# A change to a kernel

A Trainium2 kernel in raw Bass for eight cores. Each change is traced through the code before it is run; then its result is given, and at the end why.

## The inputs

The reference program's inputs, by name, type and shape, before any split over the cores:

~~~text
x: float32 [32, 64, 256]
ctx_512: float32 [32, 64, 64]
L0_attn_q_w: float32 [256, 256]
L0_attn_q_b: float32 [256]
L0_attn_k_w: float32 [256, 256]
L0_attn_k_b: float32 [256]
L0_attn_v_w: float32 [256, 256]
L0_attn_v_b: float32 [256]
L0_attn_o_w: float32 [256, 256]
L0_attn_o_b: float32 [256]
L0_xattn_q_norm_w: float32 [256]
L0_xattn_k_norm_w: float32 [64]
L0_xattn_w_out: float32 [256, 256]
L0_ffn_Wq: float32 [256, 256]
L0_ffn_Wk: float32 [256, 256]
L0_ffn_Wv: float32 [256, 256]
L0_ffn_Wo: float32 [256, 256]
L0_ffn_w_ln1: float32 [256]
L0_ffn_w_ln2: float32 [256]
L0_ffn_Wr: float32 [8, 256]
L0_ffn_Wg: float32 [8, 512, 256]
L0_ffn_Wu: float32 [8, 512, 256]
L0_ffn_Wd: float32 [8, 256, 512]
L1_attn_w_qkv: float32 [384, 256]
L1_attn_b_qkv: float32 [384]
L1_attn_w_out: float32 [256, 256]
L1_attn_b_out: float32 [256]
L1_xattn_Wq: float32 [2048, 256]
L1_xattn_w_kc_q: float32 [16, 128, 192]
L1_xattn_w_kc_kv: float32 [16, 128, 64]
L1_xattn_W_qr: float32 [16, 192, 64]
L1_xattn_W_kr: float32 [16, 64, 64]
L1_xattn_Wo: float32 [256, 2048]
L1_ffn_weight_up: float32 [1024, 256]
L1_ffn_weight_down: float32 [256, 1024]
L1_ffn_norm_weight: float32 [256]
L1_ffn_gamma: float32 [256]
~~~

## The kernel

This version passes the check below. Parts that the changes do not touch are left out, as marked.

~~~python
from collections import namedtuple
from contextlib import ExitStack
import math
import numpy as np
import concourse.bass as bass
from concourse import mybir
ALU = mybir.AluOpType
ACT = mybir.ActivationFunctionType
AX = mybir.AxisListType
F32 = mybir.dt.float32
BF16 = mybir.dt.bfloat16
F32R = mybir.dt.float32r
U32 = mybir.dt.uint32
CORES = 8
B, S, D = 32 // CORES, 64, 256
DC = 64
P = 128
PAIRS = B // 2
TOK = B * S
KC = D // P
E, I = 8, 512
GT = min(512, TOK)
H1, QC, KV = 16, 192, 64
QH = QC // 2
# ... lines 25 to 51 left out
def shape_tables():
# ... lines 53 to 57 left out
    sin, cos = rope_tables(S, 16, False)
    sign = np.where(np.arange(16) < 8, -1.0, 1.0)
    out["cos16"], out["sin16"] = np.tile(cos, (2, 1)), np.tile(sin * sign, (2, 1))
    out["mask_g4"] = (r[:, None] % 64) // 16 == np.arange(4)
# ... lines 62 to 68 stand in the diff
    out["cos64"], out["sin64"] = np.tile(cos, (2, 1)), np.tile(sin * sign, (2, 1))
    fold = [(0, 0), (1, 0), (1, 1), (2, 1)]
    out["mask_fold"] = np.stack([(t * P + r) // QH == 2 * p + h for t, p in fold for h in range(2)], 1)
# ... lines 72 to 79 left out
    def __init__(self, sem, base=0):
        self.sem, self.base = sem, base
def pipelined(eng, groups, per, stages):
    deepest = max(lag for _, lag in stages)
    for unit in range(groups * per + deepest):
        for stage, lag in stages:
            if 0 <= unit - lag < groups * per:
                stage((unit - lag) // per, (unit - lag) % per)
def wait_done(eng, sem, unit, times=1):
    eng.wait_ge(sem.sem, sem.base + (unit + 1) * times)
def wait_freed(eng, sem, unit, back, times=1):
    if isinstance(unit, int) and unit < back:
        return
    eng.wait_ge(sem.sem, sem.base + (unit + 1 - back) * times)
def least(value, limit):
    return min(value, limit) if isinstance(value, int) else value
def decoder(nc, dram, out):
    with ExitStack() as ctx:
        def sbuf(name, shape, dt=F32):
            return ctx.enter_context(nc.sbuf_tensor(name, shape, dt))
        def signals_of(prefix, names):
            return {n: Signal(ctx.enter_context(nc.semaphore(f"{prefix}_{n}"))) for n in names.split()}
# ... lines 102 to 107 left out
        with nc.sbuf_tensor("XT_r", [P, KC, TOK], F32R) as XT_r:
# ... lines 109 to 111 left out
        with nc.sbuf_tensor("big_r", [P, 16384], F32R) as big_r, nc.sbuf_tensor("mid_r", [P, 12288], F32R) as mid_r:
            with nc.sbuf_tensor("work_r", [P, 9792], F32R) as work_r:
                pass
        big = sbuf("big", [P, 16384])
        mid = sbuf("mid", [P, 12288])
# ... lines 117 to 126 left out
        ps = ctx.enter_context(nc.psum_tensor("ps", [P, 8, 512], F32))
        T, SM = part(tables, TABLES), part(small, SMALL)
# ... lines 129 to 131 left out
        x_parts = big_r[:, 11008:11008 + 2 * KC * TOK].rearrange("p (n k t) -> p n k t", n=2, k=KC)
# ... lines 133 to 139 left out
        kbd = wk.kbd.rearrange("p (b n) -> p b n", b=2)
        vbd = wk.vbd.rearrange("p (b n) -> p b n", b=2)
# ... lines 142 to 146 left out
        xe = wk.xe.rearrange("p (b k t) -> p b k t", b=2, k=KC)
# ... lines 148 to 152 left out
        def stat_cols(slot, j, n=1):
            return stat[:, slot * 64 + j:slot * 64 + j + n]
        def dve_add_residual(L, i, slot, unit, pair, acc, out_ready, acc_times=1):
# ... lines 156 to 182 left out
        def dve_norm_rms(L, unit, slot, to):
            wait_done(nc.vector, L.s.rstd, unit)
            nc.vector.tensor_scalar(to, xn[:, slot].rearrange("p (a c) -> p a c", a=2), stat_cols(slot, 8), stat_cols(slot, 25),
                                    ALU.subtract, ALU.mult).then_inc(L.s.xo.sem, 1)
        def pool_store_x(L, unit, slot, pair):
            wait_done(nc.gpsimd, L.s.y, unit)
            nc.gpsimd.tensor_tensor(X[:, pair, :], X[:, pair, :], xn[:, slot], ALU.add).then_inc(L.s.x_stored.sem, 1)
# ... lines 190 to 193 left out
        def dve_mean_square(L, unit, slot):
            wait_done(nc.vector, L.s.ss, unit)
            nc.vector.tensor_scalar(stat_cols(slot, 13), stat_cols(slot, 12), 1.0 / D, L.rms, ALU.mult,
                                    ALU.add).then_inc(L.s.ms.sem, 1)
        def pool_rms(L, unit, slot):
            wait_done(nc.gpsimd, L.s.ms, unit)
            nc.gpsimd.tensor_tensor(stat_cols(slot, 14), stat_cols(slot, 13), T.negsq, ALU.pow).then_inc(L.s.rr.sem, 1)
# ... lines 201 to 208 stand in the diff
                wait_freed(nc.tensor, L.s.xe, unit, 1)
# ... lines 210 to 243 stand in the diff
        def wait_sublayer(eng, L):
            eng.wait_ge(L.s.x_stored.sem, L.s.x_stored.base + PAIRS)
            if L.transposes:
                wait_done(eng, L.s.xt_stored if L.router else L.s.xe, PAIRS - 1)
# ... lines 248 to 278 left out
        def lin_pe():
# ... lines 280 to 283 left out
            def project(i, k):
# ... lines 285 to 363 left out
        def lin_dve():
# ... lines 365 to 386 left out
            def keep_heads(i, k):
# ... lines 388 to 391 left out
                for b in range(2):
                    ins = dve.tensor_tensor(kvz[:, k, 2 * b:2 * b + 2, :], ps[:, 4 + b, 0:272].rearrange("p (h n) -> p h n", h=2),
                                            mask, ALU.mult)
                ins.then_inc(s.kvz_masked.sem, 1)
            def divide(i, k):
# ... lines 397 to 406 left out
                for h in range(2):
                    rec = lin_rec[:, k, 8 * h:8 * h + 8, None].broadcast_to([P, 8, 16])
                    ins = dve.tensor_tensor(an[:, k, h * P:(h + 1) * P].rearrange("p (n e) -> p n e", n=8),
# ... lines 410 to 426 left out
        def soft(kind, drop, **k):
# ... lines 428 to 435 left out
            if kind == "self0":
                signals["y"] = Signal(soft_sems["own_y"].sem)
# ... lines 438 to 444 stand in the diff
        QUANT = "xw amax gam inv_gam q1 q2 part down own_y"
        def only(names):
            return " ".join(n for n in counted if n not in names.split())
        cross = soft("cross", QUANT + " xn ss ms rr summed k xt_stored x_high qk_psum v_psum xb avT1 routed lg", scale=0.25, rms=1e-5, next_eps=1e-5, xt_scale=SM.ln1, masked=True, v_ahead=None)
# ... lines 449 to 451 left out
        latent = soft("latent", "xn avt x_high rope xq kbd qk_psum v_psum xb ss ms rr xo routed lg xtr xe xt_stored " + QUANT, scale=1.0,
                      next_eps=1e-6, v_ahead=None, transposes=False)
        ffn = soft("ffn", only("xw amax gam inv_gam q1 q2 xo xtr xe scored exped pt0 pt1 ptc0 ptc1 part down o y stats aggr "
                               "eps rstd xn x_stored"), transposes=False)
        qry = named(**signals_of("qry", "q mult add t out"), high=Signal(lin.s.ex.sem, PAIRS), low=Signal(lin.s.qk.sem, PAIRS))
# ... lines 457 to 461 left out
        x_high = sbuf("x_high", [P, KC, TOK], F32R)
        latent_k = sbuf("latent_k", [P, PAIRS, P])
        qts = sbuf("qts", [P, H1 // 2, TOK])
# ... lines 465 to 468 left out
        def score_banks(L, u):
            second = {"cross": ps[:, 5:8:2, :], "self0": ps[:, 6:8, :], "latent": ps[:, 5:8:2, :]}
            return second[L.kind] if u and L.kind in second else ps[:, 0:2, :]
# ... lines 472 to 497 left out
        key_turn = sems("key_turn", "copied cross_psum cross_copied")
# ... lines 499 to 511 left out
        def spread_cross_keys_pool():
            nc.gpsimd.wait_ge(key_turn.cross_copied.sem, 1)
            for p in range(PAIRS):
                dst = kbd[:, p, 0:512].rearrange("p (b g t) -> p b g t", b=2, g=4)
                keys = kT[:, p, 0].rearrange("p (b t) -> p b t", b=2)[:, :, None, :].broadcast_to([P, 2, 4, 64])
                nc.gpsimd.tensor_tensor(dst, keys, T.mask_g4[:, None, :, None].broadcast_to([P, 2, 4, 64]), ALU.mult).then_inc(cross.s.kbd.sem, 1)
        def cross_values_act():
# ... lines 519 to 521 left out
            for p in range(PAIRS):
                for b in range(2):
                    for x in range(2):
                        dst = head_values(cross, p)[64 * x:64 * x + 64, b, :, 16 * x:16 * x + 16]
                        src = ctx_tok[64 * b:64 * b + 64, p, :].rearrange("p (g x d) -> p g x d", g=2, x=2)[:, :, x, :]
                        ins = act.activation(dst, src, ACT.Copy)
# ... lines 528 to 538 left out
        def latent_keys_act():
            nc.scalar.wait_ge(latent.s.qk_t.sem, latent.s.qk_t.base + 1)
            nc.scalar.activation(latent_k[:, :, :], ps[:, 7, 256:512].rearrange("p (b t) -> p b t", b=2), ACT.Copy).then_inc(key_turn.copied.sem, 1)
        def latent_values_act():
            act, s = nc.scalar, latent.s
            act.wait_ge(s.zero.sem, s.zero.base + 1)
            act.wait_ge(fold.kv.sem, 4)
            for p in range(PAIRS):
                for b in range(2):
                    for x in range(2):
                        ins = act.activation(vbd[64 * x:64 * x + 64, p, b * P + 64 * x:b * P + 64 * x + 64],
                                             ctx_tok[64 * b:64 * b + 64, p, :], ACT.Copy)
                ins.then_inc(s.vbd.sem, 1)
        def keep_warm(bank, n):
            for _ in range(n):
                nc.tensor.matmul(ps[:, bank, :], ident_bf[:, :], causal[:, :], start=True, stop=True)
        def soft_pe(L):
            s, pe = L.s, nc.tensor
            def project(i, k):
                u, us, p, slot, a = at(L, i, k)
# ... lines 559 to 564 stand in the diff
                        mm = pe.transpose(ps[:, 6, m * P:(m + 1) * P], xq[:, slot, m * P:(m + 1) * P], T.ident)
# ... lines 566 to 571 stand in the diff
                wq, wkk, nk = (early.f_q, early.f_k, 2) if L.kind == "self0" else (l1a_w.a_q, l1a_w.a_k, 1)
                for w, n, bank, at0 in ((wq, 2, q_bank(L, p), 0), (wkk, nk, k_bank(L, p), 256)):
                    for m in range(n):
                        for kc in range(KC):
# ... lines 576 to 578 left out
            def project_values(i, k):
# ... lines 580 to 585 left out
                wait_freed(pe, s.vbd, p, 1)
                wait_freed(pe, s.xe, p, L.v_ahead + 1)
                if L.router:
                    wait_freed(pe, s.lg, p, L.v_ahead + 2)
                if L.kind == "self1":
                    pe.wait_ge(key_turn.copied.sem, 1)
                for kc in range(KC):
                    mm = pe.matmul(ps[:, 7 if L.kind == "self1" else 5, 256:256 + nv], XT[:, kc, p * P:(p + 1) * P], wv[:, kc * nv:(kc + 1) * nv],
                                   start=kc == 0, stop=kc == 1)
                mm.then_inc(s.v_psum.sem, 1)
# ... lines 596 to 608 stand in the diff
                    for c in range(2):
                        pe.matmul(score_banks(L, u)[:, c, :], ident_bf[:, :], causal[:, :], start=True, stop=True)
                for b in range(2):
                    rb = slice(64 * b, 64 * b + 64)
                    for c in range(2):
                        rc = slice(64 * c, 64 * c + 64)
# ... lines 615 to 624 stand in the diff
                                mm = pe.matmul(score_banks(L, u)[rb, c, a * 256:(a + 1) * 256], qT[rc, slot, a, rb],
                                               kbd[rc, slot, n * 256:(n + 1) * 256], start=False, stop=True,
                                               skip_group_check=True)
                mm.then_inc(s.scored.sem, 1)
            def turn(i, k):
# ... lines 630 to 636 left out
                for half, copied, full in ((0, s.ptc0, s.pt0), (1, s.ptc1, s.pt1)):
                    wait_freed(pe, copied, u, 1)
# ... lines 639 to 659 left out
            def values(i, k):
# ... lines 661 to 667 left out
                for n in range(8):
# ... lines 669 to 672 left out
                    for b in range(2):
                        rb = slice(64 * b, 64 * b + 64)
# ... lines 675 to 677 left out
            def turn_heads(i, k):
                u, us, p, slot, a_unit = at(L, i, k)
                if L.kind != "self1":
                    wait_done(pe, s.subbed, PAIRS - 1)
# ... lines 682 to 689 left out
            def project_out(i, k):
# ... lines 691 to 693 left out
                if L.kind == "latent":
                    if p:
                        wait_freed(pe, s.y, p, 1)
# ... lines 697 to 702 stand in the diff
                    wait_done(pe, s.subbed, PAIRS - 1)
                pairs = {"cross": [(avT[:, us, a], early.x_o, a) for a in range(2)],
# ... lines 705 to 708 left out
                    rhs = o_parts[:, at0[0], at0[1]] if w is None else w[:, at0 * D:(at0 + 1) * D]
                    mm = pe.matmul(ps[:, 7, 0:D], lhs, rhs, start=n == 0, stop=n == len(pairs) - 1)
# ... lines 711 to 718 stand in the diff
            if L.kind == "latent":
                run(pe, L, [(turn, g.turn), (scores, g.scores), (project_out, g.out), (latent_values, g.turn)])
                return
            stages = [(scores, g.scores)] + ([(project, g.project)] if L.kind == "self1" else []) + ([(project_values, g.values_in)] if L.kind != "cross" else [])
            stages += [(turn, g.turn)] + (fold_stage(fold_pe, 0) if L.kind == "self1" else []) + [(turn_heads, g.out)]
            stages += [(values, g.turn), (project_out, g.out)]
            stages += [(turn_x, g.turn_x)] + (fold_stage(fold_pe, 1) if L.kind == "self1" else [(project, g.project)])
            run(pe, L, stages)
        def soft_act(L):
# ... lines 728 to 735 stand in the diff
                    return
                wait_done(act, s.qk_t if L.kind == "cross" else s.qk_psum, p)
                wait_freed(act, s.scored, p, 2, L.upp)
                if L.kind in ("cross", "self0"):
                    act.activation(qT[:, slot], ps[:, q_bank(L, p), 0:256].rearrange("p (a t) -> p a t", a=2),
                                   ACT.Copy).then_inc(s.q.sem, 1)
                else:
                    for m in range(2):
                        ins = act.activation(qT[:, slot, m], ps[:, 6, m * P:(m + 1) * P], ACT.Identity, bias=SM.l1_qb[:, m:m + 1])
                    ins.then_inc(s.q.sem, 1)
                    wait_freed(act, s.kbd, p, 2)
                    act.activation(kT[:, slot, 0], ps[:, 6, 256:384], ACT.Identity, bias=SM.l1_kb).then_inc(s.k.sem, 1)
            def spread_v(i, k):
# ... lines 749 to 755 left out
                for b in range(2):
                    rb = slice(64 * b, 64 * b + 64)
                    for x in range(2):
                        rx = slice(64 * x, 64 * x + 64)
                        dst = head_values(L, slot)[rx, b, :, 16 * x:16 * x + 16].rearrange("p (c a g) d -> p c a g d", c=2, a=2)
                        src = ps[rb, 5, 256:512].rearrange("p (a c g x d) -> p a c g x d", a=2, c=2, g=2, x=2)
                        for c in range(2):
                            ins = act.activation(dst[:, c], src[:, :, c, :, x, :], ACT.Copy)
# ... lines 764 to 779 left out
            def copy_av(i, k):
                u, us, p, slot, a = at(L, i, k)
                if L.kind == "latent":
                    wait_freed(act, s.o, p, 1)
                    act.wait_ge(s.av.sem, s.av.base + 2 * u + 1)
                    act.activation(c_parts[:, 0, 0:4], ps[:, 4, :].rearrange("p (n t) -> p n t", n=4), ACT.Copy).then_inc(s.avT.sem, 1)
                    wait_done(act, s.av, u, 2)
                    act.activation(c_parts[:, 0, 4:8], ps[:, 6, :].rearrange("p (n t) -> p n t", n=4), ACT.Copy).then_inc(s.avT1.sem, 1)
# ... lines 788 to 794 left out
                act.activation(avT[:, us, 0:wide // P], ps[:, bank, 0:wide].rearrange("p (a t) -> p a t", t=P), ACT.Copy).then_inc(s.avT.sem, 1)
# ... lines 796 to 800 left out
            stages += [(copy_pt, g.turn)] + (fold_stage(fold_act, 0) if L.kind == "self1" else [])
            stages += [(copy_av, g.out)] if L.kind != "latent" else []
            stages += [(square, g.out + 1)] if not L.norm else []
# ... lines 804 to 821 stand in the diff
        def soft_dve(L):
            s, dve = L.s, nc.vector
            def bank(u):
                return score_banks(L, u).rearrange("p c (n t) -> p c n t", t=64)
            def top(i, k):
                u, us, p, slot, a = at(L, i, k)
                wait_done(dve, s.scored, u)
                dve.tensor_reduce(scores_max[:, us].rearrange("p (c n) -> p c n", c=2), bank(u), AX.X, ALU.max).then_inc(s.maxed.sem, 1)
            def below_top(i, k):
# ... lines 831 to 833 left out
                dve.tensor_tensor(sd[:, us].rearrange("p (c n t) -> p c n t", c=2, t=64), bank(u),
                                  scores_max[:, us].rearrange("p (c n) -> p c n", c=2)[:, :, :, None].broadcast_to([P, 2, 8, 64]), ALU.subtract).then_inc(s.subbed.sem, 1)
            def inverse_sum(i, k):
                u, us, p, slot, a = at(L, i, k)
                wait_done(dve, s.exped, u)
                dve.tensor_reduce(scores_sum[:, us], sd[:, us].rearrange("p (n t) -> p n t", t=64), AX.X,
                                  ALU.add).then_inc(s.summed.sem, 1)
# ... lines 841 to 846 left out
            def divide_heads(i, k):
# ... lines 848 to 855 left out
                dst = head_out[:, us, 0:16 * d].rearrange("p (m x d) -> p m x d", x=2, d=d)
                dve.tensor_tensor(dst, out_heads[:, :, 0:2 * d].rearrange("p m (x d) -> p m x d", x=2),
                                  inv[:, :, :, None].broadcast_to([P, 8, 2, d]), ALU.mult).then_inc(s.normed.sem, 1)
            def rotate_q(i, k):
# ... lines 860 to 872 left out
                for m in range(2):
                    ins = dve.tensor_tensor(xq[:, slot, m * P:(m + 1) * P].rearrange("p (c g d) -> p c g d", c=2, g=4),
                                            by_tile(xr)[:, m], by_tile(part2)[:, m], ALU.add)
                ins.then_inc(s.xq.sem, 1)
            def spread_k(i, k):
# ... lines 878 to 880 left out
                for m in range(2):
                    dst = kbd[:, slot, m * 512:(m + 1) * 512].rearrange("p (b g t) -> p b g t", b=2, g=4)
# ... lines 883 to 888 stand in the diff
                wait_freed(dve, s.av, u, 1, 2 if L.kind == "latent" else 1)
                dve.tensor_copy(pT[:, 4:8], ps[:, 3, :].rearrange("p (n t) -> p n t", n=4)).then_inc(s.ptc1.sem, 1)
            def spread_v(i, k):
# ... lines 892 to 897 left out
                for b in range(2):
                    rb = slice(64 * b, 64 * b + 64)
                    for x in range(2):
                        rx = slice(64 * x, 64 * x + 64)
                        dst = head_values(L, slot)[rx, b, :, 8 * x:8 * x + 8]
                        src = ps[rb, 7, 256:320].rearrange("p (g x d) -> p g x d", g=4, x=2)[:, :, x, :]
                        bias = SM.l1_vb[rb].rearrange("p (g x d) -> p g x d", g=4, x=2)[:, :, x, :]
                        ins = dve.tensor_tensor(dst, src, bias, ALU.add)
                ins.then_inc(s.vbd.sem, 1)
            def post(step):
                def stage(i, k):
                    u, us, p, slot, a = at(L, i, k)
                    if a == L.upp - 1:
                        step(p, slot)
                return stage
            def add(p, slot):
# ... lines 914 to 949 left out
        def soft_pool(L):
            s, pool = L.s, nc.gpsimd
            if L.kind in ("self0", "self1"):
# ... lines 953 to 958 stand in the diff
                split_low(pool, moe.w_low_pool, 1, 2)
            def load(i, k):
# ... lines 961 to 963 left out
                if L.bias_x:
                    pool.tensor_tensor(X[:, p, :], X[:, p, :], SM.l1_ob, ALU.add).then_inc(s.xb.sem, 1)
            def spread_k(i, k):
# ... lines 967 to 970 left out
                wait_freed(pool, s.scored, p, 2, L.upp)
                heads, mask = (8, T.mask_g8) if L.kind == "self1" else (4, T.mask_g4)
                for m in range(2 if L.kind == "self0" else 1):
                    n = 2 * heads * 64
                    dst = kbd[:, slot, m * n:(m + 1) * n].rearrange("p (b g t) -> p b g t", b=2, g=heads)
                    keys = kT[:, slot, m].rearrange("p (b t) -> p b t", b=2)[:, :, None, :].broadcast_to([P, 2, heads, 64])
                    ins = pool.tensor_tensor(dst, keys, mask[:, None, :, None].broadcast_to([P, 2, heads, 64]), ALU.mult)
                ins.then_inc(s.kbd.sem, 1)
            def post(step):
                def stage(i, k):
                    u, us, p, slot, a = at(L, i, k)
                    if a == L.upp - 1:
                        step(p, slot)
                return stage
            g = L.lags
            stages = [(load, g.scores)] if L.bias_x else []
            if not L.norm:
                stages += [(post(lambda p, slot: pool_rms(L, p, slot)), g.out + 1)]
# ... lines 989 to 995 stand in the diff
            run(pool, L, stages)
        def cross_keys_dve():
# ... lines 998 to 1003 left out
            def step(ins):
                n[0] += 1
                ins.then_inc(s.dve_keys.sem, 1)
# ... lines 1007 to 1010 left out
            dve.tensor_scalar(ss, ss, 1.0 / DC, 1e-5, ALU.mult, ALU.add).then_inc(s.key_ms.sem, 1)
# ... lines 1012 to 1032 left out
        moe = sems("moe", "top idx gap ex one p1 p2 idxf hot hot1 hot2 cw cwe gu silu h h_high h_low w_high w_low w_low_pool down acc")
# ... lines 1034 to 1201 left out
        def split_high_act(e, n):
            nc.scalar.wait_ge((ld.expert0, ld.expert1)[e % 2].sem, 16 * (e // 2) + 16)
            nc.scalar.activation(piece_of(w_parts[e % 2][:, 0], n), piece_of(raw[e % 2], n), ACT.Copy).then_inc(moe.w_high.sem, 1)
        def split_low(eng, done, e, n):
            eng.wait_ge(moe.w_high.sem, PIECES * e + n + 1)
            eng.tensor_tensor(piece_of(w_parts[e % 2][:, 1], n), piece_of(raw[e % 2], n),
                              piece_of(w_parts[e % 2][:, 0], n).bitcast(F32), ALU.subtract).then_inc(done.sem, 1)
# ... lines 1209 to 1224 left out
        norm = named(stats=Signal(moe.top.sem, PAIRS), aggr=Signal(moe.idx.sem, PAIRS), eps=Signal(moe.gap.sem, 1),
                     rstd=Signal(moe.ex.sem, 1), x=Signal(lin.s.an.sem, PAIRS), xtr=Signal(lin.s.atr.sem, PAIRS),
                     xe=Signal(lin.s.anT.sem, PAIRS))
# ... lines 1228 to 1230 left out
        def norm_dve():
# ... lines 1232 to 1238 left out
            dve.tensor_scalar(norm_rstd, norm_moments[:, :, 1], LN_EPS, None, ALU.add).then_inc(norm.eps.sem, 1)
            dve.wait_ge(norm.rstd.sem, norm.rstd.base + 1)
            for p in range(PAIRS):
                dve.tensor_scalar(X[:, p, :], X[:, p, :], norm_moments[:, p, 0:1], norm_rstd[:, p:p + 1], ALU.subtract,
                                  ALU.mult).then_inc(norm.x.sem, 1)
        def norm_pool():
# ... lines 1245 to 1250 stand in the diff
                    for kc in range(KC):
                        at0 = kc * 2 * P + q * P
                        mm = nc.tensor.transpose(ps[:, n, at0:at0 + P], X[:, 2 * n + q, kc * P:(kc + 1) * P], T.ident)
                mm.then_inc(norm.xtr.sem, 1)
        def norm_act():
            for n in range(PAIRS // 2):
                nc.scalar.wait_ge(norm.xtr.sem, norm.xtr.base + n + 1)
                nc.scalar.activation(XT[:, :, 2 * n * P:2 * (n + 1) * P], ps[:, n, :].rearrange("p (k t) -> p k t", k=KC),
                                     ACT.Copy).then_inc(norm.xe.sem, 1)
        fold = named(**signals_of("fold", "psum act dve kv"), low=Signal(lin.s.low.sem, PAIRS),
                     x_high=Signal(lin.s.kb.sem, PAIRS), x_low=Signal(lin.s.vb.sem, PAIRS))
# ... lines 1262 to 1270 left out
        def fold_stage(do, place):
# ... lines 1272 to 1275 left out
            for lag in range(0, len(FOLD_TURNS), 2 * PAIRS):
                def stage(i, k, lag=lag):
                    turn = lag + 2 * PAIRS * i + k
# ... lines 1279 to 1327 left out
        def fold_dve(n):
# ... lines 1329 to 1335 left out
            else:
                parts, full = fold_places(n)
                dve.wait_ge(fold.act.sem, n + 1)
                dve.tensor_tensor(parts[1], full, parts[0].bitcast(F32), ALU.subtract).then_inc(fold.dve.sem, 1)
        def fold_low_pool(n):
            kind, at0 = steps[n]
            if kind == "s":
                nc.gpsimd.wait_ge(fold.act.sem, n + 1)
                nc.gpsimd.tensor_tensor(fold_s[1][:, at0 // 2, at0 % 2], fold_s_full[:, at0 // 2, at0 % 2],
                                        fold_s[0][:, at0 // 2, at0 % 2].bitcast(F32), ALU.subtract).then_inc(fold.low.sem, 1)
        def rotate_kv_dve():
            dve = nc.vector
            t1 = mid[:, 2048:2048 + PAIRS * KV].rearrange("p (t n) -> p t n", t=PAIRS)
            t2 = mid[:, 3072:3072 + PAIRS * KV].rearrange("p (t n) -> p t n", t=PAIRS)
            dve.tensor_tensor(t1, ctx_tok[:, :, :], T.cos64[:, None, :].broadcast_to([P, PAIRS, KV]), ALU.mult).then_inc(fold.kv.sem, 1)
            for x in range(2):
                dst, src = slice(32 * x, 32 * x + 32), slice(32 - 32 * x, 64 - 32 * x)
                dve.tensor_tensor(t2[:, :, dst], ctx_tok[:, :, src], T.sin64[:, None, dst].broadcast_to([P, PAIRS, 32]),
                                  ALU.mult).then_inc(fold.kv.sem, 1)
            dve.wait_ge(fold.kv.sem, 3)
            dve.tensor_tensor(ctx_tok[:, :, :], t1, t2, ALU.add).then_inc(fold.kv.sem, 1)
# ... lines 1357 to 1367 stand in the diff
                for t in range(3):
                    j = 3 * u + t
                    wait_freed(pe, qry.mult, j, 3)
                    for x in range(2):
                        for y, (a, b) in enumerate(PRODUCTS):
                            for kc in range(KC):
                                at0 = x * H1 * QH + (3 * k + t) * P
                                mm = pe.matmul(ps[:, 2 * t + x, 0:GT], fold_q[:, a, kc, at0:at0 + P],
                                               (x_high, XT_r)[b][:, kc, bass.ds(i * GT, GT)], start=y + kc == 0, stop=y + kc == 3)
# ... lines 1377 to 1386 stand in the diff
                        for y, (a, b) in enumerate(PRODUCTS):
                            mm = pe.matmul(ps[:, 6 + pair, 0:GT], fold_s[a][:, k, x, m], rotated[k % 2][:, b, t, x], start=n + y == 0,
                                           stop=n + y == 5)
                    mm.then_inc(qry.t.sem, 1)
            pipelined(pe, TOK // GT, 4, [(make, 0), (to_keys, 1)])
        def wait_rotated_freed(eng, u, t):
            if u >= 2:
                eng.wait_ge(qry.t.sem, 2 * (u - 1) - (1 if t == 0 else 0))
        def query_dve():
            dve = nc.vector
            def low(j):
                u, t = j // 3, j % 3
                wait_rotated_freed(dve, u, t)
                wait_done(dve, qry.high, j)
                dve.tensor_tensor(rotated[u % 2][:, 1, t], turned[:, t, 0::2], rotated[u % 2][:, 0, t].bitcast(F32), ALU.subtract).then_inc(qry.low.sem, 1)
            steps_of_query = 4 * (TOK // GT) * 3
            for j in range(steps_of_query + 2):
                if j < steps_of_query:
                    k, t = j // 3 % 4, j % 3
                    wait_done(dve, qry.q, j)
                    wait_freed(dve, qry.low, j, 3)
                    halves_in = ps[:, 2 * t:2 * t + 2, 0:GT].rearrange("p x (b s) -> p x b s", s=S)
                    for n in range(2):
                        table = rope_q[:, 2 * n:2 * n + 2, t, None, :].broadcast_to([P, 2, GT // S, S])
                        ins = dve.tensor_tensor(turned[:, t, 2 * n:2 * n + 2].rearrange("p x (b s) -> p x b s", s=S), halves_in, table, ALU.mult)
                    ins.then_inc(qry.mult.sem, 1)
                if j >= 2:
                    low(j - 2)
        def query_pool():
            pool = nc.gpsimd
            def combine(i, k):
                u = 4 * i + k
                for t in range(3):
# ... lines 1420 to 1443 stand in the diff
        up_q = sbuf("up_q", [P, KC * HID], BF16)[:, :]
        down_q = sbuf("down_q", [P, HID // P * D], F32R)[:, :]
# ... lines 1446 to 1448 left out
        def ternary_sum_act(n):
            nc.scalar.wait_ge(ld.ffn.sem, 16)
            nc.scalar.activation((up_q, down_q)[n], (fw.up, fw.down)[n], ACT.Abs, accum_out=tst[:, n:n + 1]).then_inc(tern.sums.sem, 1)
# ... lines 1452 to 1622 left out
            sp.dma_start(big[:, 12288:], dram["latent"][:, 12288:]).then_inc(ld.latent_q.sem, 16)
            wait_parts(sp, E - 2)
            sp.dma_start(big[:, 4096:7168], dram["latent"][:, 4096:7168]).then_inc(ld.latent_kq.sem, 16)
            sp.wait_ge(moe.down.sem, PAIRS * E)
            sp.dma_start(big[:, 7168:12288], dram["latent"][:, 7168:12288]).then_inc(ld.latent_o.sem, 16)
            sp.dma_start(big[:, 0:4096], dram["latent"][:, 0:4096]).then_inc(ld.latent_s.sem, 16)
# ... lines 1629 to 1634 left out
        def _(pool):
# ... lines 1636 to 1648 left out
            pool.wait_ge(norm.xe.sem, norm.xe.base + PAIRS // 2)
            soft_pool(grouped)
            wait_sublayer(pool, grouped)
            pool.memset(wk.vbd, 0.0).then_inc(latent.s.zero.sem, 1)
# ... lines 1653 to 1656 left out
        def _(pe):
            lin_pe()
            pe.wait_ge(ld.early.sem, 16)
            pe.wait_ge(setup.causal.sem, 1)
            pe.wait_ge(setup.ident.sem, 1)
# ... lines 1662 to 1677 stand in the diff
        def _(act):
            lin_act()
            soft_act(cross)
# ... lines 1681 to 1690 left out
        @block.vector
        def _(dve):
# ... lines 1693 to 1702 stand in the diff
            moe_dve()
            dve.wait_ge(moe.acc.sem, PAIRS * E)
            norm_dve()
            dve.wait_ge(norm.xe.sem, norm.xe.base + PAIRS // 2)
# ... lines 1707 to 1743 left out
    latent = {"wq": i["L1_xattn_Wq"].reshape(H1, P, D).transpose(1, 0, 2), "wkcq": i["L1_xattn_w_kc_q"].transpose(1, 0, 2),
              "wqr": top64(wqr), "wkr": top64(i["L1_xattn_W_kr"].transpose(2, 0, 1).reshape(KV, -1)),
              "wkckv": i["L1_xattn_w_kc_kv"].transpose(1, 0, 2), "wo": halves(i["L1_xattn_Wo"].T)}
# ... lines 1747 to 1754 left out
    own = slice(core * B, (core + 1) * B)
# ... lines 1756 to 1770 left out
~~~

## The check

Each version is built for the chip and then run in the instruction-level simulator with its race detector on. The run must end, and the outputs must be finite and agree with the reference within bounds. A version can fail by a data race, a semaphore race, a deadlock, NaN or inf, wrong values, a read of memory that it has not written, or a refusal by the build. The simulator fills memory that was never written with NaN and refuses most reads of bytes that still belong to an earlier tile. The race detector takes semaphore waits and drains, with what follows from them, as order. Queue order serves between TensorE's matmuls and transposes, except in the row-tile case below; on another engine it does not order a compute instruction's write after an earlier compute instruction's read, whatever the distance. It also counts as data races, when nothing orders them, two engines on one PSUM bank and 32-partition quadrant, reads included; two matmuls from different row tiles of one tiling mode into one bank and quadrant; and two Pool instructions in which different Q7 cores both read or both write the same 16 partitions, the cores being counted from each operand's start partition. A wait on an engine's compute instruction covers its earlier compute instructions. Most reads of SBUF or PSUM bytes last written under another tensor's name are refused, padding included.

## Change 1, to the kernel above

~~~diff
--- before.py
+++ after.py
@@ -62,7 +62,7 @@
     out["mask_g8"] = (r[:, None] % 64) // 8 == np.arange(8)
     sin, cos = rope_tables(S, QC, True)
     rows = (np.arange(3)[None, :] * P + r[:, None]) % QH
-    kinds = [cos[:, :QH], sin[:, :QH], sin[:, QH:], cos[:, QH:]]
+    kinds = [cos[:, :QH], -sin[:, :QH], sin[:, QH:], cos[:, QH:]]
     out["rope_q"] = np.stack([k.T[rows] for k in kinds], 1).reshape(P, -1)
     sin, cos = rope_tables(S, KV, True)
     sign = np.where(np.arange(KV) < KV // 2, -1.0, 1.0)
@@ -201,8 +201,8 @@
         def dve_scale_rms(L, unit, slot):
             wait_done(nc.vector, L.s.rr, unit)
             nc.vector.tensor_scalar(xo[:, slot], xn[:, slot], stat_cols(slot, 14), None, ALU.mult).then_inc(L.s.xo.sem, 1)
-        def xt_bank(L, p):
-            return {"cross": 2, "self0": (5, 3)[p], "self1": 6}[L.kind]
+        def xt_bank(L, p, kc):
+            return (4, (3, 5)[kc])[p] if L.kind == "self0" else 2 if L.kind == "cross" else p
         def pe_transpose_x(L, unit, slot):
             wait_done(nc.tensor, L.s.xo if L.rms else L.s.x_stored, unit)
             if not L.router:
@@ -210,34 +210,37 @@
             if L.v_ahead is not None:
                 nc.tensor.wait_ge(L.s.vbd.sem, L.s.vbd.base + least(unit + 1 + L.v_ahead, PAIRS))
             if L.kind == "self1":
-                wait_freed(nc.tensor, fold.x_low, unit, 1)
+                wait_done(nc.tensor, L.s.subbed, 2 * PAIRS - 1)
             src = xo[:, slot] if L.rms else X[:, unit, :]
             for kc in range(KC):
-                mm = nc.tensor.transpose(ps[:, xt_bank(L, unit), kc * P:(kc + 1) * P], src[:, kc * P:(kc + 1) * P], T.ident)
+                mm = nc.tensor.transpose(ps[:, xt_bank(L, unit, kc), kc * P:(kc + 1) * P], src[:, kc * P:(kc + 1) * P], T.ident)
             mm.then_inc(L.s.xtr.sem, 1)
         def act_copy_xt(L, unit, slot):
             wait_done(nc.scalar, L.s.xtr, unit)
             for kc in range(KC):
                 scale = L.xt_scale[:, kc:kc + 1] if L.xt_scale is not None else 1.0
                 dst = x_parts[:, 0, kc, unit * P:(unit + 1) * P] if L.router else x_high[:, kc, unit * P:(unit + 1) * P] if L.kind == "self1" else XT[:, kc, bass.ds(unit * P, P)]
-                a = nc.scalar.activation(dst, ps[:, xt_bank(L, unit), kc * P:(kc + 1) * P], ACT.Copy, scale=scale)
-            a.then_inc((L.s.x_high if L.router else L.s.xe).sem, 1)
+                a = nc.scalar.activation(dst, ps[:, xt_bank(L, unit, kc), kc * P:(kc + 1) * P], ACT.Copy, scale=scale)
+                if L.router:
+                    a.then_inc(L.s.x_high.sem, 1)
+            if not L.router:
+                a.then_inc(L.s.xe.sem, 1)
         def act_copy_router_xt(L, unit):
             wait_done(nc.scalar, L.s.xt_stored, unit)
             for kc in range(KC):
-                a = nc.scalar.activation(xe[:, unit, kc, :], ps[:, xt_bank(L, unit), kc * P:(kc + 1) * P], ACT.Copy,
+                a = nc.scalar.activation(xe[:, unit, kc, :], ps[:, xt_bank(L, unit, kc), kc * P:(kc + 1) * P], ACT.Copy,
                                          scale=L.xt_scale[:, kc:kc + 1])
             a.then_inc(L.s.xe.sem, 1)
         def dve_low_x(L, unit, slot):
             wait_done(nc.vector, L.s.xe, unit)
             own = slice(unit * P, (unit + 1) * P)
-            nc.vector.tensor_tensor(XT_r[:, :, own], ps[:, 6, 0:KC * P].rearrange("p (k t) -> p k t", k=KC),
+            nc.vector.tensor_tensor(XT_r[:, :, own], ps[:, unit, 0:KC * P].rearrange("p (k t) -> p k t", k=KC),
                                     x_high[:, :, own].bitcast(F32), ALU.subtract).then_inc(fold.x_low.sem, 1)
         def dve_store_low_xt(L, unit):
-            wait_done(nc.vector, L.s.x_high, unit)
             for kc in range(KC):
+                nc.vector.wait_ge(L.s.x_high.sem, L.s.x_high.base + KC * unit + kc + 1)
                 own = slice(unit * P, (unit + 1) * P)
-                ins = nc.vector.scalar_tensor_tensor(out=x_parts[:, 1, kc, own], in0=ps[:, xt_bank(L, unit), kc * P:(kc + 1) * P],
+                ins = nc.vector.scalar_tensor_tensor(out=x_parts[:, 1, kc, own], in0=ps[:, xt_bank(L, unit, kc), kc * P:(kc + 1) * P],
                                                      scalar=L.xt_scale[:, kc:kc + 1], in1=x_parts[:, 0, kc, own].bitcast(F32),
                                                      op0=ALU.mult, op1=ALU.subtract)
             ins.then_inc(L.s.xt_stored.sem, 1)
@@ -438,7 +441,7 @@
             project = 1 if kind == "cross" else 0
             n = project + (1 if kind == "latent" else 2)
             turn = n + (2 if kind == "latent" else 1)
-            turn_x = turn + 3
+            turn_x = turn + (2 if kind == "self1" else 3)
             lags = named(project=project, scores=n, values_in=n, turn=turn, out=turn + 1, turn_x=turn_x, route=turn_x + 1)
             return named(**{**dict(lags=lags, kind=kind, upp=1, bias_x=False, norm=True, rms=None, transposes=True, router=False,
                                    xt_scale=None, v_ahead=3, masked=False, twice=False, next_eps=None, s=named(**signals)), **k})
@@ -559,6 +562,7 @@
                 if a:
                     return
                 if L.kind == "cross":
+                    keep_warm(5, 2 if p else 18)
                     wait_done(pe, s.xq, p)
                     wait_freed(pe, s.q, p, 1)
                     for m in range(2):
@@ -566,6 +570,9 @@
                     mm.then_inc(s.qk_t.sem, 1)
                     return
                 if L.kind == "self0":
+                    if p == PAIRS - 1:
+                        keep_warm(2, 2)
+                        pe_transpose_x(cross, p, slot)
                     wait_done(pe, cross.s.xe, p)
                 else:
                     wait_freed(pe, s.k, p, 1)
@@ -596,13 +603,18 @@
             def scores(i, k):
                 u, us, p, slot, a_unit = at(L, i, k)
                 if L.kind == "latent":
-                    pe.wait_ge(qry.out.sem, 8)
-                    pe.wait_ge(key_turn.copied.sem, 1)
-                else:
-                    wait_done(pe, s.q, p)
-                    wait_done(pe, s.kbd, p)
-                    if L.kind == "self1":
-                        wait_freed(pe, s.subbed, u, 1)
+                    if p == 0:
+                        for copied, heads in ((6, (4, 5)), (7, (6,)), (8, (7,))):
+                            pe.wait_ge(qry.out.sem, copied)
+                            mm = latent_scores_pe(p, heads)
+                    else:
+                        mm = latent_scores_pe(p, range(8))
+                    mm.then_inc(s.scored.sem, 1)
+                    return
+                wait_done(pe, s.q, p)
+                wait_done(pe, s.kbd, p)
+                if L.kind == "self1":
+                    wait_freed(pe, s.subbed, u, 1)
                 if not L.masked:
                     pe.matmul(score_banks(L, u)[:, 0, 0:2], ident_bf[:, :], ident_bf[:, 0:2], start=True, stop=True)
                 if L.masked:
@@ -615,10 +627,6 @@
                         if L.kind == "self1":
                             mm = pe.matmul(ps[rb, c, :], qT[rc, slot, a_unit, rb], kbd[rc, slot, b * 512:(b + 1) * 512],
                                            start=True, stop=True)
-                        elif L.kind == "latent":
-                            for h in range(8):
-                                mm = pe.matmul(score_banks(L, p)[rb, c, h * 64:(h + 1) * 64], qts[rc, h, p * P + 64 * b:p * P + 64 * b + 64],
-                                               latent_k[rc, p, rb], start=True, stop=True)
                         else:
                             for a in range(2):
                                 n = b if L.kind == "cross" else 2 * a + b
@@ -697,6 +705,8 @@
                         keep_warm(7, 6)
                     wait_done(pe, c_low, u, 2)
                 else:
+                    if L.kind == "self1" and p == PAIRS - 1:
+                        keep_warm(3, 6)
                     wait_done(pe, s.avT, u)
                 wait_freed(pe, s.y, p, 1)
                 if L.kind != "self1":
@@ -711,8 +721,14 @@
                 mm.then_inc(s.o.sem, 1)
             def turn_x(i, k):
                 u, us, p, slot, a = at(L, i, k)
+                if L.kind == "cross":
+                    if p == PAIRS - 1:
+                        return
+                    keep_warm(3, 3)
                 if L.kind == "self0":
                     keep_warm(2, 3)
+                if L.kind == "self1" and p == PAIRS - 1:
+                    keep_warm(3, 11)
                 if a == L.upp - 1:
                     pe_transpose_x(L, p, slot)
             g = L.lags
@@ -728,8 +744,13 @@
             s, act = L.s, nc.scalar
             def copy_xt(i, k):
                 u, us, p, slot, a = at(L, i, k)
+                if L.kind == "cross" and p == PAIRS - 1:
+                    return
                 if a == L.upp - 1:
                     act_copy_xt(L, p, slot)
+            def copy_last_xt(i, k):
+                if k == 0:
+                    act_copy_xt(cross, PAIRS - 1, PAIRS - 1)
             def copy_qkv(i, k):
                 u, us, p, slot, a = at(L, i, k)
                 if a:
@@ -804,18 +825,16 @@
             stages += [(copy_xt, g.turn_x)] if L.transposes else []
             stages += [(copy_router_xt, g.turn_x + 2)] if L.router else []
             if L.kind == "self0":
-                stages += [(lambda i, k: k or split_high_act(1, 2), g.out)]
+                stages += [(lambda i, k: k or ternary_sum_act(1), g.out)]
             if L.kind == "cross":
                 stages += [(lambda i, k: k or ternary_sum_act(0), g.scores), (lambda i, k: k or split_high_act(0, 0), g.scores),
                            (lambda i, k: k and split_high_act(0, 1), g.out)]
             stages += [(exponent, g.scores)]
-            if L.kind == "self0":
-                stages += [(lambda i, k: k or ternary_sum_act(1), g.project)]
-            if L.kind == "self0":
-                stages += [(lambda i, k: k and split_high_act(1, 1), g.scores)]
             stages += [(copy_av, g.turn)] if L.kind == "latent" else [(copy_qkv, g.project)] if L.kind != "self1" else []
             if L.kind == "self0":
-                stages += [(lambda i, k: k and split_high_act(0, 2), g.project), (lambda i, k: k and split_high_act(1, 0), g.project)]
+                stages += [(copy_last_xt, g.project)]
+                stages += [(lambda i, k: split_high_act(*((1, 1) if k else (0, 2))), g.project)]
+                stages += [(lambda i, k: split_high_act(1, 2 if k else 0), g.project)]
             if L.kind == "self1":
                 stages = [(copy_qkv, g.project)] + stages
             run(act, L, stages + (fold_stage(fold_act, 1) if L.kind == "self1" else []))
@@ -883,6 +902,10 @@
                     keys = ps[:, k_bank(L, p), 256 + m * P:256 + (m + 1) * P].rearrange("p (b t) -> p b t", b=2)[:, :, None, :]
                     ins = dve.tensor_tensor(dst, keys.broadcast_to([P, 2, 4, 64]), mask, ALU.mult)
                 ins.then_inc(s.kbd.sem, 1)
+                if p == 0:
+                    dve.wait_ge(cross.s.vbd.sem, PAIRS)
+                    rotate_kv_dve()
+                    split_low(dve, moe.w_low, 0, 0)
             def copy_pt(i, k):
                 u, us, p, slot, a = at(L, i, k)
                 wait_done(dve, s.pt1, u)
@@ -953,6 +976,7 @@
                 clear_values_pool(L)
             if L.kind == "self0":
                 pool.wait_ge(fold.kv.sem, 4)
+                split_low(pool, moe.w_low, 0, 1)
                 split_low(pool, moe.w_low_pool, 0, 2)
                 split_low(pool, moe.w_low_pool, 1, 0)
                 split_low(pool, moe.w_low, 1, 1)
@@ -989,7 +1013,7 @@
             if L.norm:
                 stages += [(post(lambda p, slot: pool_rstd(L, p, slot)), g.out)]
             if L.kind == "self0":
-                stages += [(post(lambda p, slot: pool_store_x(L, p, slot, p)), g.out)]
+                stages += [(post(lambda p, slot: pool_store_x(L, p, slot, p)), g.out + 2)]
             stages += [(spread_k, g.project)] if L.kind == "self1" else []
             if L.kind == "self1":
                 stages += fold_stage(fold_low_pool, 0) + fold_stage(fold_low_pool, 1)
@@ -1245,6 +1269,7 @@
             nc.gpsimd.wait_ge(norm.eps.sem, norm.eps.base + 1)
             nc.gpsimd.tensor_tensor(norm_rstd, norm_rstd, T.negsq.broadcast_to([P, PAIRS]), ALU.pow).then_inc(norm.rstd.sem, 1)
         def norm_pe():
+            keep_warm(1, 12)
             for n in range(PAIRS // 2):
                 for q in range(2):
                     nc.tensor.wait_ge(norm.x.sem, norm.x.base + 2 * n + q + 1)
@@ -1357,11 +1382,22 @@
         turned = work[:, 0:12 * GT].rearrange("p (b n t) -> p b n t", b=3, n=4)
         rotated = [t.rearrange("p (a n x t) -> p a n x t", a=2, n=3, x=2) for t in (big_r[:, 0:12 * GT], work_r[:, 4672:4672 + 12 * GT])]
         rope_q = T.rope_q.rearrange("p (n t s) -> p n t s", n=4, t=3)
+        def latent_scores_pe(p, heads):
+            banks = score_banks(latent, p)
+            for b in range(2):
+                rb = slice(64 * b, 64 * b + 64)
+                for c in range(2):
+                    rc = slice(64 * c, 64 * c + 64)
+                    for h in heads:
+                        mm = nc.tensor.matmul(banks[rb, c, h * 64:(h + 1) * 64], qts[rc, h, p * P + 64 * b:p * P + 64 * b + 64],
+                                              latent_k[rc, p, rb], start=True, stop=True)
+            return mm
         def query_pe():
             pe = nc.tensor
             def make(i, k):
                 u = 4 * i + k
                 if k == 0:
+                    keep_warm(5, 4)
                     pe.wait_ge(fold.act.sem, H1)
                     pe.wait_ge(fold.dve.sem, H1)
                     pe.wait_ge(fold.x_low.sem, fold.x_low.base + PAIRS)
@@ -1377,10 +1413,16 @@
                     mm.then_inc(qry.q.sem, 1)
             def to_keys(i, k):
                 u = 4 * i + k
-                wait_freed(pe, qry.out, u, 1, 2)
+                if k == 3:
+                    pe.wait_ge(qry.out.sem, 4)
+                    pe.wait_ge(qry.mult.sem, 3 * u + 1)
+                    pe.wait_ge(key_turn.copied.sem, 1)
+                    latent_scores_pe(0, range(4))
                 pe.wait_ge(fold.act.sem, H1 + 8 + 2 * k + 2)
                 pe.wait_ge(fold.low.sem, fold.low.base + 2 * k + 2)
                 for pair in range(2):
+                    if u:
+                        pe.wait_ge(qry.out.sem, 2 * (u - 1) + pair + 1)
                     pe.wait_ge(qry.low.sem, qry.low.base + 3 * u + 2 + pair)
                     terms = [(x, m, t) for m, (t, q) in enumerate(TILE_PAIRS) if q == pair for x in range(2)]
                     for n, (x, m, t) in enumerate(terms):
@@ -1420,24 +1462,27 @@
                     j = 3 * u + t
                     b = t
                     wait_done(pool, qry.mult, j)
-                    pool.tensor_tensor(turned[:, b, 0], turned[:, b, 0], turned[:, b, 1], ALU.subtract)
-                    pool.tensor_tensor(turned[:, b, 2], turned[:, b, 2], turned[:, b, 3], ALU.add).then_inc(qry.add.sem, 1)
+                    pool.tensor_tensor(turned[:, b, 0::2], turned[:, b, 0::2], turned[:, b, 1::2], ALU.add).then_inc(qry.add.sem, 1)
             pipelined(pool, TOK // GT, 4, [(combine, 0)])
         def query_act():
             act = nc.scalar
-            def high(i, k):
-                u = 4 * i + k
-                for t in range(3):
-                    b = t
-                    wait_rotated_freed(act, u, t)
-                    wait_done(act, qry.add, 3 * u + t)
-                    act.activation(rotated[u % 2][:, 0, t], turned[:, b, 0::2], ACT.Copy).then_inc(qry.high.sem, 1)
-            def copy(i, k):
-                u = 4 * i + k
-                for pair in range(2):
-                    wait_done(act, qry.t, 2 * u + pair)
-                    act.activation(qts[:, 2 * k + pair], ps[:, 6 + pair, 0:GT], ACT.Copy).then_inc(qry.out.sem, 1)
-            pipelined(act, TOK // GT, 4, [(high, 0), (copy, 1)])
+            def high(u, t):
+                wait_rotated_freed(act, u, t)
+                wait_done(act, qry.add, 3 * u + t)
+                act.activation(rotated[u % 2][:, 0, t], turned[:, t, 0::2], ACT.Copy).then_inc(qry.high.sem, 1)
+            def copy(u, pair):
+                wait_done(act, qry.t, 2 * u + pair)
+                act.activation(qts[:, 2 * u + pair], ps[:, 6 + pair, 0:GT], ACT.Copy).then_inc(qry.out.sem, 1)
+            for u in range(4):
+                high(u, 0)
+                high(u, 1)
+                if u:
+                    copy(u - 1, 0)
+                high(u, 2)
+                if u:
+                    copy(u - 1, 1)
+            for pair in range(2):
+                copy(3, pair)
         tern = sems("tern", "sums total mean inv scaled up down gs")
         ffn_raw = big[:, 12288:16384]
         fw = part(ffn_raw, FFN)
@@ -1662,16 +1707,17 @@
             soft_pe(cross)
             soft_pe(causal_self)
             ternary_total_pe()
+            keep_warm(1, 4)
             wait_done(pe, causal_self.s.xt_stored, PAIRS - 1)
             moe_pe()
             pe.wait_ge(moe.acc.sem, PAIRS * E)
             norm_pe()
             latent_keys_pe()
+            keep_warm(1, 2)
             pe.wait_ge(norm.xe.sem, norm.xe.base + PAIRS // 2)
             pe.wait_ge(ld.l1a.sem, 80)
             soft_pe(grouped)
             query_pe()
-            pe.wait_ge(qry.out.sem, TOK // GT * 8)
             soft_pe(latent)
             ffn_pe()
         @block.scalar
@@ -1693,10 +1739,6 @@
             cross_keys_dve()
             lin_dve()
             soft_dve(cross)
-            dve.wait_ge(cross.s.vbd.sem, PAIRS)
-            rotate_kv_dve()
-            for n in range(2):
-                split_low(dve, moe.w_low, 0, n)
             soft_dve(causal_self)
             ternary_mean_dve()
             wait_sublayer(dve, causal_self)
~~~

### Trace

1. Hunks in order.
 - a) `shape_tables`: the second rope_q kind is negated.
 - b) `xt_bank(L, p, kc)`: cross uses bank 2; self0 uses bank 4 for p=0 and banks 3/5 by kc for p=1; self1 uses bank p.
 - c) `pe_transpose_x` for self1 waits `subbed` 2*PAIRS-1 in place of `x_low`. `act_copy_xt` increments `x_high` once per kc for the router. `dve_low_x` reads bank `unit`. `dve_store_low_xt` waits per kc.
 - d) `turn_x` lag for self1 becomes turn+2.
 - e) Cross `project` gains keep_warm(5, ...). Self0 `project` at p=1 does keep_warm(2,2) and the last cross transpose.
 - f) Latent `scores` are split around `latent_scores_pe`, partly inside `query_pe`.
 - g) keep_warm(3, ...) is added in project_out and turn_x. Cross turn_x skips the last pair.
 - h) ACT: cross copy_xt skips the last pair, self0 runs `copy_last_xt`, and the split_high and ternary stages are regrouped.
 - i) DVE: `rotate_kv_dve` and split_low(0,0) move into self0 `spread_k` at p=0; split_low(0,1) moves to Pool.
 - j) Pool self0: `pool_store_x` lag is g.out+2.
 - k) norm_pe, make and the pe block gain keep_warm.
 - l) query: one Pool add per step over strided halves; ACT is reordered; the wait on `qry.out` before soft_pe(latent) is removed.

2. Constants: B=4, S=64, P=128, PAIRS=2, TOK=256, GT=256, KC=2. So TOK//GT=1 and `query_pe` has u=0..3. `turned[:, b, n]` is 256 wide. A score bank is 8 heads of 64 columns.

3. Rope sign. Before: n=0 minus n=1 at slot 0, and n=2 plus n=3 at slot 2. After: `turned[:, b, 0::2] + turned[:, b, 1::2]`, that is slot 0 = n0+n1 and slot 2 = n2+n3. In the multiplication, table n=0 covers kinds 0,1 = cos, -sin, so slot 1 carries the negative sine. Values are equal. `add` is incremented once per step as before. In place, out equals in0 elementwise, and each Q7 core works on its own 16 partitions. Closed.

4. Query counts on ACT. `high(u,t)` runs for j=3u+t; `copy(u-1,0)` comes after high(u,1) and `copy(u-1,1)` after high(u,2). Can ACT and PE cycle? `wait_rotated_freed(act,u,t)` at u=2, t=0 waits qry.t ≥ 1, and for t≥1 qry.t ≥ 2; these belong to to_keys(0), issued after make(1). PE make(u) needs `qry.mult` freed for j-3: mult j-3 on DVE needs q j-3 and low j-6; low j-6 needs high j-6. High(1,1) is issued before copy(0,0). to_keys(0) runs on PE after make(1) and needs low of u=0 step 2 for pair 0 (`3u+2+pair` = 2), and 3 for pair 1.
 DVE issues low(j-2) after mult j. Low(0..2) come after mult 2..4, whose q values are make(1) steps 0 and 1, already issued. No cycle at u=0.

5. Latent scores inside `to_keys` at k=3, u=3. PE waits `qry.out` ≥ 4, `qry.mult` ≥ 10 and `key_turn.copied` ≥ 1. Out=4 is copy(1,1), which ACT issues after high(2,2), needing add 9, mult 9. make(3) has been issued before to_keys(2); pipelined runs unit 3 as make(3), to_keys(2), then unit 4 as to_keys(3). So out 4 rests on to_keys(1), done. mult 10 is DVE step j=9 (u=3, t=0), whose q came from make(3). Closed for order.
 ACT order at u=3: high(3,0), high(3,1), copy(2,0), high(3,2), copy(2,1). High(3,0) needs qry.t ≥ 3, which is to_keys(1) pair 0; satisfied. So none of these waits by ACT rests on to_keys(3).

6. Which banks do the early scores write? For latent, `score_banks(L, u)` gives ps[:,0:2] for u=0 and banks 5,7 for u=1, with `latent_scores_pe(0, range(4))` writing banks 0 and 1, columns 0..255. make uses bank 2t+x: t=0 uses banks 0,1. The reader is DVE's mult j=9 at `ps[:, 2*t:2*t+2, 0:GT]`; wait mult ≥ 10 covers it. The last use of banks 0,1 is u=3, t=0. Closed.
 Operands: `qts[rc, h, ...]` for h=0..3 are copies u=0,1, both pairs, out ≥ 4. `latent_k` from `copied`. Heads 4,5 need copies of u=2 (out 6), head 6 out 7, head 7 out 8. The waits in `scores` are (6,(4,5)), (7,(6,)), (8,(7,)). Exact. qry.out has only ACT as incrementer. Closed.

7. Does `key_turn.copied` ≥ 1 mean latent_k's copy? `latent_keys_act` is the printed incrementer and self1's `project_values` uses the same wait. `latent_k` itself reads `ps[:, 7, 256:512]`, written by latent_keys_pe, before grouped. Closed.

8. Latent scores at p=1 have no wait for out, but p=0 ran first on the same queue with out ≥ 8, so qts is complete. The banks are 5 and 7. The users of bank 7 are to_keys pair 1, read by ACT copy (6+pair), out 8 covers it. Bank 5 is make t=2, x=1, read by DVE mult 12: to_keys(3) pair 1 waits qry.low ≥ 3*3+3 = 12, which follows all mults. Closed. Bank 7 is also written by project_out(0), `ps[:, 7, 0:D]`; stage order is turn, scores, project_out, latent_values. With lag g.scores = n = 0+1 = 1, g.turn = n+2 = 3 and g.out = 4, scores(1) is unit 2 and project_out(0) is unit 4. Its wait, `subbed` PAIRS-1, is printed. Closed.
 The start flags: each 64-column score matmul has start=True, clearing bits of its bank and quadrants but never data, and nothing accumulates, so heads written at different times keep their values.
 Row tiles: c=0 uses rows 0–63 and writes bank index 0; c=1 uses rows 64–127 and writes bank 1. One bank sees one row tile. Before the early call, make's full-row matmuls wrote these banks and DVE had read them. In-flight to_keys write 6/7. Closed.

9. Removed wait on qry.out=8 before soft_pe(latent). What does latent `turn` write? Its lag is 3 and scores run before. Closed.
 The `to_keys` wait, formerly `wait_freed(qry.out, u, 1, 2)` = 2u, is now per pair 2(u-1)+pair+1: for u=1, 1 and 2. Bank 6+pair was read by that copy. Closed. At u=0 bank 6,7 users are from grouped, self1's project_values in 7 and project in 6 among them; before, `wait_freed` at u=0 returned as well. Self1's project_out in bank 7 is read by DVE's add, which precedes x_stored and xtr, hence x_low. Closed.

10. keep_warm(5, 4) in make(0) comes before the waits on fold.act/dve/x_low. Who last touched bank 5? In self1 the `values` and heads banks stand in partly omitted lines. `project_values` for self1 uses 7, `project` 6, scores `ps[rb, c]` banks 0,1, pt 2,3 (copy_pt reads `ps[:, 3, :]`).
 copy_av reads a `bank` not printed. By then PE has waited avT of the last unit in project_out(p=1), and avT comes from ACT's copy of the turned heads. out_heads is read by DVE before `normed`, hence before avT. Fold banks in `fold_places` are left out; fold_pe's PSUM bank is not printed. fold stage 1 comes in the final stages after turn_x. If a fold turn used bank 5 and its reader were pending, this would collide, which the printed lines cannot show. Open but unproved.

11. Self1 transposes in banks 0 and 1. `pe_transpose_x` waits `subbed` of 2*PAIRS-1, i.e. subbed ≥ base+2*PAIRS = 4 units. Does self1 have upp=2? Scores index `qT[rc, slot, a_unit, rb]`, and `wait_done(L.s.subbed, 2*PAIRS-1)` with self1's `wait_freed(subbed,u,1)` fit two units a pair; q is 256 wide and a unit has 16 heads as 2×8. `twice=False` and `upp=1` are defaults with the grouped call unprinted.
 With 2 units, subbed 4 is below_top of unit 3, the last reader of banks 0,1. Where is scores(3) against turn_x of pair 0? The lags for self1 are project 0, scores 2, turn 3, out 4, turn_x 5. Pair 0's turn_x comes at a=1, unit 1 (lag 5), slot 6 in pipeline time; scores(3) is time 5. So the wait is satisfiable, as scores(3) waits `subbed` 3 and is already issued. Closed.

12. keep_warm(3, 6) in self1's project_out at p=1 and keep_warm(3, 11) in turn_x at p=1: bank 3 is the target of `turn` half 1, read by copy_pt (`ps[:, 3, :]`), incrementing ptc1.
 When project_out runs for p=1 its units are 2 and 3 (a=0,1 unless guarded; the guard is left out). At time out+2=6: turn(3) is issued at time 3+3=6, in the stage order (scores, project, project_values, turn, ..., turn_heads, values, project_out). So at time 6 PE issues turn(3) writing bank 3 and later project_out(2), whose keep_warm, if p==1 there, would write bank 3 before copy_pt. But values(3) at g.turn = same time precedes project_out in the stages list, and it needs pT, whose omitted waits must include ptc1 of unit 3; pT is copied from banks 2,3. turn_heads is listed before values, at lag out. So values(3) waits ptc1(3) before project_out(2)'s keep_warm. Closed, on that required read of pT.

13. Cross. turn_x: keep_warm(3, 3) for p=0 only. Cross lags: project 1, scores 3, turn 4, out 5, turn_x 7. At time 7, turn(1) was at time 5, and values(1) at 5 waited ptc1(1). Bank 3 is free. xt bank for cross is 2: turn's half 0 target, equally free after ptc0(1). Closed.
 Cross project's keep_warm(5, 18/2): bank 5 is cross's second score bank (5,7 for u=1). At p=0 (time 1) nothing of cross has used bank 5, but lin's last reader of bank 5 is `keep_heads`, `ps[:, 4 + b, 0:272]` on DVE, of lin's last step. lin_pe's later waits are left out, though lin's numerators and output projections need kvz_masked, hence that read. p=1 (time 2): scores(0) comes at time 3, so bank 5 still holds no scores.
 Other cross users of bank 5: self-attention values use 5 only for non-cross. `key_turn.cross_psum` uses an unprinted bank. Stays open where unprinted.

14. Last cross transpose moved to self0 project at p=1. Code: `keep_warm(2, 2)`, then `pe_transpose_x(cross, 1, 1)`, then wait cross.s.xe ≥ 2. Lags for self0 are project 0, scores 2, turn 3, out 4, turn_x 6; upp is 1. Project(0) on PE at time 0 has already waited cross xe ≥ 1, so ACT has read bank 2 before keep_warm(2, 2). On ACT, `copy_last_xt` runs at k=0 after copy_qkv(0), waits cross xtr ≥ 2, and PE project(1) at time 1 needs nothing later from ACT. No cycle. An unprinted wait on cross xe in the ACT block would matter, but it is left out.

15. Self0's own transposes. `xt_bank` is `(4, (3, 5)[kc])[p]`: p=0 gives 4 for kc=0 and for kc=1; p=1 gives 3 and 5. ACT now runs, for unit 0:
 - kc=0: reads ps[:, 4, 0:128], then `a.then_inc(L.s.x_high.sem, 1)`, value 1;
 - kc=1: reads ps[:, 4, 128:256], then value 2.
 DVE waits `L.s.x_high.base + KC * unit + kc + 1`: 1 for kc=0, then reads ps[:, 4, 0:128]; 2 for kc=1.
 Is DVE's first read ordered against ACT's second? The wait at 1 is met by ACT's kc=0 alone. ACT's kc=1 follows at once with no wait on DVE. So ScalarE and VectorE both read bank 4, all four quadrants, unordered. The Trainium skill (PSUM) counts ScalarE-read with VectorE-read on one bank × quadrant as a collision even at disjoint columns. The old code waited for both copies before DVE read. For p=1, kc=0 is bank 3 and kc=1 bank 5, so there the split is safe; p=0 has no such split.

16. Can anything else order the p=0 pair? DVE's preceding wait is only x_high, and ACT's next wait on xt_stored stands in act_copy_router_xt, two lags later. Nothing orders them. Both instructions run on every schedule and overlap in time, since DVE starts on kc=0's completion just as ACT starts kc=1.

17. Moved low splits: `moe.w_low` gets DVE's (0,0), then Pool's (0,1) and (1,1). Before, split_high(1,1) followed exponent(1), whose subbed came after DVE's splits; now it precedes the scores, so Pool's (1,1) is unordered with DVE's (0,0). A waiter at 2 could be met by either. PE's expert waits come after self0's xt_stored, which covers all three increments; SP's waits are left out. Possible only.

18. ACT split order: time 0 gives (0,2), (1,0); time 1 gives (1,1), (1,2), so w_high counts 3, 4, 5, 6 match split_low's waits. `rotate_kv_dve` after spread_k(0) waits cross vbd, an earlier increment; Pool's fold.kv wait is met. No cycle.

19. Ranking: step 15 is certain on every schedule: two engines in bank 4 at self0's pair 0. The w_low ordering of step 17 depends on unseen waits and comes second. The forecast is a data race through a PSUM bank conflict.

Verdict before the run: it fails with a data race (chance of passing: 7 in 100).

### Result

The version failed with a data race.

~~~text
RaceCondition: Single-core race (core 0)
WRITE(mid_r) without proper synchronization with prior op READ(mid) which is DVE instruction #86, but this WRITE is only synchronized with DVE instructions through #79.
Prior Instruction I-3000 : DVE TensorTensor wait:S[fold_kv]>=3 out=[dt.float32@ctx_tok_set:[[128, 128], [1, 128]]] in=[dt.float32@mid_set+2048:[[12288, 128], [1, 128]], dt.float32@mid_set+3072:[[12288, 128], [1, 128]]] op=AluOpType.add  update:S[fold_kv]++1
Current Instruction I-2349 : ACT Activation wait:S[ld_expert1]>=16 out=[dt.float32r@mid_r_set+2048:[[12288, 128], [1, 1024]]] in=[dt.float32@big_set+9984:[[16384, 128], [1, 1024]], 0, 1, 0] func=ActivationFunctionType.Copy  update:S[moe_w_high]++1
~~~

## Trying a fix

The prior I-3000 is DVE's last rotate_kv_dve add: it reads t1 at mid+2048 and t2 at mid+3072. The current I-2349 is ACT writing mid_r+2048, 1024 wide, from big+9984: by these offsets likely split_high_act(1, 2). ACT is ordered only after DVE #79, while the add is #86. The change moved the rotation behind self0's spread_k(0) and this split from g.out to unit 1 of g.project, before exponent(0), whose DVE inputs would have ordered it. Step 18 checked cycles, not this overlap. ACT has to wait for fold.kv 4, the add's own increment; a wait just before this piece leaves both moves intact. Another wait cut too short is step 15's bank 4: pair 0 must wait for both x_high increments, while pair 1's separate banks keep the split.

~~~diff
--- before.py
+++ after.py
@@ -239,5 +239,5 @@
         def dve_store_low_xt(L, unit):
             for kc in range(KC):
-                nc.vector.wait_ge(L.s.x_high.sem, L.s.x_high.base + KC * unit + kc + 1)
+                nc.vector.wait_ge(L.s.x_high.sem, L.s.x_high.base + KC * unit + (kc + 1 if unit else KC))
                 own = slice(unit * P, (unit + 1) * P)
                 ins = nc.vector.scalar_tensor_tensor(out=x_parts[:, 1, kc, own], in0=ps[:, xt_bank(L, unit, kc), kc * P:(kc + 1) * P],
@@ -835,4 +835,5 @@
                 stages += [(copy_last_xt, g.project)]
                 stages += [(lambda i, k: split_high_act(*((1, 1) if k else (0, 2))), g.project)]
+                stages += [(lambda i, k: k and act.wait_ge(fold.kv.sem, 4), g.project)]
                 stages += [(lambda i, k: split_high_act(1, 2 if k else 0), g.project)]
             if L.kind == "self1":
~~~

ACT's overwrite now follows the fourth fold.kv increment, hence both scratch reads. DVE reaches it after spread_k(0), fed by PE's earlier project(0), so no cycle appears. For pair 0, DVE starts in bank 4 only after both ACT reads, and the target 2 is reachable without DVE. No count changes. The remaining risk is a later fault the first hid: keep_warm in bank 5 or 3 beside an unprinted reader, or the unseen w_low waits. Chance of passing: 72 in 100.

The patched version failed with a semaphore race.

~~~text
SemaphoreRace: SP (I-69) waits for semaphore $239 moe_w_low >= 2, which can be met by DVE (I-3003) (incremented it to 1), Pool (I-143) (incremented it to 2) and also by Pool (I-143) (incremented it to 2), Pool (I-149) (incremented it to 3): on hardware the wait may pass after either.
~~~

### A second try, on top of the first

The mid_r race no longer shows; the check now stops at another fault, the one step 17 left as possible. SP's I-69 waits w_low 2. I-3003 is DVE's split_low(0, 0); Pool's I-143 and I-149 are its first two w_low increments, (0, 1) and (1, 1). The wait means the two expert 0 pieces, but both Pool increments can fill it while DVE's is missing. Before the change (1, 1) needed w_high 5, which ACT gave after exponent(1), behind DVE's splits; now ACT gives it in project and nothing orders DVE first. An uncounted increment is safe once ordered after the counted ones, so Pool can wait for w_low 2 before (1, 1). Only (0, 0) and (0, 1) can fill that wait. Returning (0, 1) to DVE alone would leave (1, 1) unordered.

~~~diff
--- before.py
+++ after.py
@@ -981,4 +981,5 @@
                 split_low(pool, moe.w_low_pool, 0, 2)
                 split_low(pool, moe.w_low_pool, 1, 0)
+                pool.wait_ge(moe.w_low.sem, 2)
                 split_low(pool, moe.w_low, 1, 1)
                 split_low(pool, moe.w_low_pool, 1, 2)
~~~

Pool's (1, 1) is now ordered after both increments that SP's wait counts, so SP cannot pass without DVE's. DVE issues (0, 0) straight after the rotation whose fold.kv 4 Pool already awaits, and it needs only w_high 1 from cross, so no cycle appears. Totals stay the same. Later w_low increments likely follow SP's reload. What may remain is a hidden fault further on, such as a keep_warm bank beside a reader whose line is left out. Chance of passing: 77 in 100.

The patched version passed the check.

The last run bears out both orderings; the patched version was not run on a chip. The two waits cure the reported races and give up ACT's overlap of (1, 2) with the rotation. The bank 4 hunk was tested by no run alone. "The wait means the two expert 0 pieces" is a guess at left-out lines; "Only (0, 0) and (0, 1) can fill that wait" rests on left-out lines too, but the pass bears it out. ACT's wait could also stand before (1, 1), holding back one more piece.

## Why change 1 failed

By the detector's rule, a write on one engine needs a wait that covers another engine's earlier read. Before the change `rotate_kv_dve` ran ahead of `soft_dve(causal_self)`, so each later `subbed` of self0 stood behind it.

For a wait for at least a count, an increment that the wait did not count but that can fill it in the place of a counted one must be ordered after the wait or after the increments that the wait counted; Pool's (1, 1) was ordered after neither.

The Trainium skill (Trainium Architecture) calls unsynchronised access to the same memory by independent engines a real hazard, so a chip could get a corrupted `ctx_tok` (not run).

The trace in hindsight. The forecast was right, but by a wrong cause: steps 15 and 16 decided it on PSUM bank 4, while the message names SBUF `mid` and `mid_r`.

Step 19 is false: "a data race through a PSUM bank conflict". Step 18 checked the moved splits for counts and cycles but not their destination (the lines that place `w_parts` are left out; the message gives the range). The patched version passes with (1, 1) issued ahead of the new `fold.kv` wait, which bears out (1, 2) as the piece.

Step 17 was right to doubt: the second run stopped there, on an SP wait whose line is left out.

Step 4 has a slip that does not change its conclusion: the `q` of mult 2 comes from make(0) step 2, not from make(1). Step 16's "overlap in time" is a guess; the printed lines show the missing order.

Step 15's fault was reported by no run. The patched version removes it: unit 0 waits for `KC`, both copies.

Steps 10 to 13 rested partly on left-out lines; the patched version leaves the `keep_warm` calls and banks that they weigh unchanged, and it passes.

To carry over. When a change moves scratch work later on one engine and a writer earlier on another, compare the column ranges of every name over that memory (`mid` and `mid_r` here), and find the wait that places the writer after the last scratch read. Where two engines come to share a counter such as `w_low`, check also that increments beyond a wait's count are ordered after the wait or after those it counts.
